# A change to a kernel

A Trainium2 kernel in raw Bass. Each change is traced through the code before it is run; then its result is given, and at the end why.

## The inputs

From the reference program:

~~~python
kernel_name = 'mk_flamingo_gated_d1_seqx_r8_8a1ce5'
~~~

The reference program's inputs, by name, type and shape:

~~~text
x: float32 [128, 64, 128]
ctx_1024: float32 [128, 64, 128]
g_xattn: float32 [1]
g_ffn: float32 [1]
L0_xattn_Wq: float32 [128, 128]
L0_xattn_Wk: float32 [128, 128]
L0_xattn_Wv: float32 [128, 128]
L0_xattn_Wp: float32 [128, 128]
L0_xattn_bp: float32 [128]
L0_ffn_gate_kernel: float32 [128, 8]
L0_ffn_w0_kernel: float32 [8, 128, 256]
L0_ffn_w1_kernel: float32 [8, 128, 256]
L0_ffn_wo_kernel: float32 [8, 256, 128]
~~~

## The kernel

This version passes the check below. Parts that the changes do not touch are left out, as marked.

~~~python
from contextlib import ExitStack
import concourse.bass as bass
from concourse import mybir
F32 = mybir.dt.float32
BF16 = mybir.dt.bfloat16
F32R = mybir.dt.float32r
U32 = mybir.dt.uint32
ALU = mybir.AluOpType
ACT = mybir.ActivationFunctionType
AX_X = mybir.AxisListType.X
P = 128
NB, S, D = 128, 64, 128
H, DH = 16, 8
NT = NB * S // P
PAIRS = H // 2
E, HID = 8, 256
ET = 2 * P
# ... lines 18 to 20 left out
ROW = D + 2
NET = 2 * NT * P // ET + E
NOWHERE = 2 * NT * P
EPS = 1e-5
SCALE = float(DH) ** -0.5
# ... lines 26 to 31 stand in the diff
        self.val = k if turn is None else unroll * turn + k
    @property
    def lap(self):
        return self.k // self.unroll + (0 if self.turn is None else self.turn)
    def buf(self, n):
        return self.k % n
# ... lines 38 to 42 left out
        self.first, self.last = -ahead, tiles - 1 + behind
        self.turns = (tiles - ahead - steady) // unroll
    def at(self, step, off):
        turn, u = step
        if turn is None:
            return Tile(self.unroll, None, u + off) if 0 <= u + off < self.tiles else None
        return Tile(self.unroll, turn, self.steady + u + off)
# ... lines 50 to 57 left out
ATTENTION = Pipeline(NT, behind=4, ahead=4, unroll=4, steady=9)
# ... lines 59 to 61 left out
def wait_for(eng, sem, t, back=0, per=1, part=None):
    v = per * (t.val - back) + (per if part is None else part + 1)
    if isinstance(v, int) and v <= 0:
        return
    eng.wait_ge(sem, v)
def wait_slot(eng, sems, t, per, back=0):
    v = per * (t.lap + 1 - back // t.unroll)
    if isinstance(v, int) and v <= 0:
        return
    eng.wait_ge(sems[t.buf(t.unroll)], v)
def carry(eng):
    eng.nop(nofuse=True)
def flamingo_block(nc, A, out):
# ... lines 75 to 82 stand in the diff
        cring = sb("cring", [P, 4, D])
        ident = sb("ident", [P, P])
# ... lines 85 to 91 stand in the diff
        gcol = sb("gcol", [P, 2])
        tg = sb("tg", [P, 2])
        bp = sb("bp", [P, D])
        bpg = sb("bpg", [P, D])
        mhalf = sb("mhalf", [P, 2])
        gatew = sb("gatew", [P, D])
        w01 = sb("w01", [P, E, 2, HID])
        wo = sb("wo", [P, E, 2, D])
        st1, st2 = sb("st1", [P, 2, 6]), sb("st2", [P, 2, 6])
        mv1, mv2 = sb("mv1", [P, 4, 2]), sb("mv2", [P, 2, 2])
        ve1, ve2 = sb("ve1", [P, 4]), sb("ve2", [P, 2, 1])
        rs1, rs2 = sb("rs1", [P, 4]), sb("rs2", [P, 2, 1])
        xn = sb("xn", [P, 2, D])
        xcT = sb("xcT", [P, 2, 2 * D])
# ... lines 106 to 117 stand in the diff
        zp = sb("zp", [P, 4, 2, ROW])
        zTs = sb("zTs", [P, 2, D])
        top = sb("top", [P, 4, 8])
        idx = sb("idx", [P, 4, 8], U32)
        idf = sb("idf", [P, 2, 2, 2])
        gap = sb("gap", [P, 2, 2])
        egap = sb("egap", [P, 2, 2])
        den2 = sb("den2", [P, 2])
        rden2 = sb("rden2", [P, 2])
        iot = sb("iot", [P, E])
        base = sb("base", [P, E])
        oh = sb("oh", [P, 2, 2, 2, E])
        chosen = sb("chosen", [P, 2, 2, E], BF16)
        before = sb("before", [P, 2, 2, E], BF16)
        place = sb("place", [P, 2, E])
        hit = sb("hit", [P, 2, 2, E])
        dest = sb("dest", [P, 2, 2, 2], U32)
# ... lines 135 to 154 stand in the diff
        st2_done, mv2_done, ve2_done, rs2_done = sem("st2_done"), sem("mv2_done"), sem("ve2_done"), sem("rs2_done")
        zn_done, z_ps, z_sb, lg_ps, lg_sb = sem("zn_done"), sem("z_ps"), sem("z_sb"), sem("lg_ps"), sem("lg_sb")
        kvr_done, z2_done, top_done, idf_done = sem("kvr_done"), sem("z2_done"), sem("top_done"), sem("idf_done")
        oh_done, gap_done, egap_done, chosen_done = sem("oh_done"), sem("gap_done"), sem("egap_done"), sem("chosen_done")
        before_done, place_ps, den2_done, rden2_done = sem("before_done"), sem("place_ps"), sem("den2_done"), sem("rden2_done")
        weight_done, place_done, hit_done, dest_done = sem("weight_done"), sem("place_done"), sem("hit_done"), sem("dest_done")
        tok_done, route_ready, pad_ready, spare_out = sem("tok_done"), sem("route_ready"), sem("pad_ready"), sem("spare_out")
        row_out = [sem(f"row_out{i}") for i in range(4)]
# ... lines 163 to 179 left out
        wcur = sb("wcur", [P, 2, 2, HID])
# ... lines 181 to 187 stand in the diff
        z_in = [sem(f"z_in{i}") for i in range(8)]
        y_out = [sem(f"y_out{i}") for i in range(8)]
# ... lines 190 to 193 left out
        def one(ap, t):
            return ap[:, t.val, :] if isinstance(t.val, int) else ap[:, bass.ds(t.val, 1), :].squeeze(1)
# ... lines 196 to 207 left out
        with nc.Block() as block:
            @block.sync
            def _(sp):
                def load(t):
# ... lines 212 to 215 left out
                    sp.dma_start(one(xres, t), one(x_d, t)).then_inc(tiles_in, 16)
                    sp.dma_start(cring[:, t.buf(4), :], one(c_d, t)).then_inc(tiles_in, 16)
                load(Tile(4, None, 0))
# ... lines 219 to 225 stand in the diff
                with sp.Fori(1, NT // 4) as turn:
                    for u in range(4):
                        load(Tile(4, turn, u))
                sp.dma_start(w01[:, :, 0, :], A["L0_ffn_w0_kernel"].rearrange("e d h -> d e h")).then_inc(experts_in, 16)
# ... lines 230 to 256 left out
                def combine_step(s):
                    if t := COMBINE.at(s, 0):
                        wait_for(sp, total_done, t, back=4)
                        carry(sp)
                        sp.dma_start(yy[:, t.buf(4), :, :, :].rearrange("p i j d -> p i (j d)"),
                                     r_d[:, bass.ds(t.val, 1), :, :].squeeze(1)).then_inc(y_in[t.buf(4)], 16)
                COMBINE.run(sp, combine_step)
            @block.tensor
# ... lines 265 to 361 stand in the diff
                    pe.wait_ge(n, NT)
# ... lines 363 to 369 stand in the diff
                        wait_slot(pe, z_in, t, 16)
                        wait_for(pe, ez_sb, t, back=2)
                        for h in range(2):
                            last = pe.transpose(psZ[t.buf(2)][:, h * P:(h + 1) * P], zin[:, t.buf(8), h, 0:D], ident[:, :])
# ... lines 374 to 395 left out
            def _(act):
# ... lines 397 to 401 left out
                act.dma_start(hmask[:, :], A["head_mask"]).then_inc(weights_in, 16)
# ... lines 403 to 460 stand in the diff
                for e in range(1, E, 2):
# ... lines 462 to 475 left out
                def combine_step(s):
                    if t := COMBINE.at(s, 0):
                        wait_for(act, total_done, t)
                        act.dma_start(o_c[:, bass.ds(t.val, 1), :, :].squeeze(1), xr_c[:, bass.ds(t.val, 1), :, :].squeeze(1)).then_inc(out_done, 16)
                COMBINE.run(act, combine_step)
# ... lines 481 to 512 stand in the diff
                        kv = psK[:, 0:2 * D].rearrange("p (a f) -> p a f", a=2)
                        cs = cosT[:, :].unsqueeze(1).broadcast_to([P, 2, D])
                        nc.vector.tensor_tensor(ropA[:, t.buf(2), :].rearrange("p (a f) -> p a f", a=2), kv, cs, ALU.mult)
                        swapped = psK[:, 0:2 * D].rearrange("p (a f o) -> p a f o", a=2, o=2)[:, :, :, ::-1]
# ... lines 517 to 535 stand in the diff
                        nc.vector.tensor_scalar(xn[:, t.buf(2), :], one(xres, t), mv1[:, t.buf(4), 0:1],
                                                rs1[:, t.buf(4):t.buf(4) + 1], ALU.subtract, ALU.mult).then_inc(xn_done, 1)
                    if t := pair:
                        wait_for(dve, hit_done, t)
                        for i in (1, 0):
                            wait_slot(dve, row_out, t + -i, 32, back=4)
                        with nc.allow_low_precision(reason="a row's number: whole and below 2**24"):
                            nc.vector.tensor_reduce(dest[:, q, :, :], hit[:, :, :, :], AX_X, ALU.add).then_inc(dest_done, 2)
                        wait_for(dve, rden2_done, t)
# ... lines 545 to 617 stand in the diff
                dve.wait_ge(table_step, 1)
                nc.vector.tensor_tensor(padrow[:, :], cnt[:, :], base[:, :], ALU.add).then_inc(table_step, 1)
# ... lines 620 to 667 left out
            def _(pool):
                nc.gpsimd.memset(ident[:, :], 0.0).then_inc(ident_ready, 1)
                pool.wait_ge(ident_ready, 1)
                nc.gpsimd.affine_select(out=ident[:, :], in_=ident[:, :], compare_op=ALU.not_equal, fill=1.0, base=0,
                                        pattern=[[-1, P]], channel_multiplier=1).then_inc(ident_ready, 1)
# ... lines 673 to 679 stand in the diff
                               allow_small_or_imprecise_dtypes=True).then_inc(route_ready, 1)
                nc.gpsimd.iota(base[:, :], pattern=[[CAP, E]], base=0, channel_multiplier=0,
# ... lines 682 to 694 left out
                def attention_step(s):
                    if t := ATTENTION.at(s, 2):
                        wait_for(pool, rope_done, t)
                        wait_for(pool, kT_ps, t, back=2)
# ... lines 699 to 711 stand in the diff
                        wait_for(pool, weight_done, pair)
                        wait_for(pool, tok_done, pair)
                        wait_for(pool, z2_done, t)
                        carry(pool)
                        for j in range(2):
# ... lines 717 to 729 stand in the diff
                        wait_for(pool, xn_done, t, back=3)
                        carry(pool)
# ... lines 732 to 741 stand in the diff
                        nc.gpsimd.tensor_tensor(before[:, q, 1, :], before[:, q, 0, :], chosen[:, q, 0, :], ALU.add).then_inc(before_done, 1)
                        wait_for(pool, before_done, t, back=1)
                        wait_for(pool, place_ps, t, back=2)
# ... lines 745 to 784 left out
~~~

## The check

Each version is built for the chip and then run in the instruction-level simulator with its race detector on. The run must end, and the outputs must be finite and agree with the reference within bounds. A version can fail by a data race, a semaphore race, a deadlock, NaN or inf, wrong values, a read of memory that it has not written, or a refusal by the build. The simulator fills memory that was never written with NaN and refuses most reads of bytes that still belong to an earlier tile.

## Change 1, to the kernel above

~~~diff
--- before.py
+++ after.py
@@ -26,6 +26,7 @@
 VW = 2 * (DH + 1)
 VPAD = 64
 VROW = (PAIRS - 1) * VW + VPAD
+HALF = H // 2 * S
 class Tile:
     def __init__(self, unroll, turn, k):
         self.unroll, self.turn, self.k = unroll, turn, k
@@ -75,8 +76,8 @@
     with ExitStack() as ctx:
         def sb(name, shape, dt=F32):
             return ctx.enter_context(nc.sbuf_tensor(name, shape, dt))
-        def ps(name):
-            return ctx.enter_context(nc.psum_tensor(name, [P, 512], F32))
+        def ps(name, banks=1):
+            return ctx.enter_context(nc.psum_tensor(name, [P, banks, 512] if banks > 1 else [P, 512], F32))
         def sem(name):
             return ctx.enter_context(nc.semaphore(name))
         xres = sb("xres", [P, NT, D])
@@ -85,7 +86,6 @@
         minus = sb("minus", [P, P], F32R)
         wnat = sb("wnat", [P, 4, D])
         wT = sb("wT", [P, 4, D])
-        wperm = sb("wperm", [P, D])
         cosT = sb("cosT", [P, D])
         sinT = sb("sinT", [P, D])
         hmask = sb("hmask", [P, 4])
@@ -106,12 +106,12 @@
         ropA = sb("ropA", [P, 2, 2 * D])
         ropB = sb("ropB", [P, 2, 2 * D])
         kvr = sb("kvr", [P, 2, 2 * D])
-        qblk = sb("qblk", [P, 2, 2, 4, S])
-        kfull = sb("kfull", [P, 2, 4, D])
+        qT = sb("qT", [P, 2, D])
+        kmask = sb("kmask", [P, 2, 4, D])
         v9 = sb("v9", [P, 4, 2, VROW])
-        ex = sb("ex", [P, 2, 2, 512])
-        mx = sb("mx", [P, 2, PAIRS], F32R)
-        pT = sb("pT", [P, 2, 2, 512])
+        ex = sb("ex", [P, 2, 2, HALF])
+        mx = sb("mx", [P, H], F32R)
+        pT = sb("pT", [P, 2, 2, HALF])
         rden = sb("rden", [P, H])
         on = sb("on", [P, 2, D])
         oT = sb("oT", [P, 2, D])
@@ -135,20 +135,19 @@
         tokid = sb("tokid", [P, NT, 2], U32)
         lower = sb("lower", [P, P], BF16)
         allone = sb("allone", [P, P], BF16)
-        psS = [ps("psS0"), ps("psS1")]
-        psP = [ps("psP0"), ps("psP1")]
+        psH = [ps("psH0", 2), ps("psH1", 2)]
         psX = ps("psX")
         psK = ps("psK")
         psO = ps("psO")
         psG = ps("psG")
         weights_in, experts_in, tiles_in = sem("weights_in"), sem("experts_in"), sem("tiles_in")
         ident_ready, zero_ready, ones_ready = sem("ident_ready"), sem("zero_ready"), sem("ones_ready")
-        wp_ready, minus_ready = sem("wp_ready"), sem("minus_ready")
+        minus_ready = sem("minus_ready")
         wT_ps, wT_sb, tanh_ready, bias_ready = sem("wT_ps"), sem("wT_sb"), sem("tanh_ready"), sem("bias_ready")
         st1_done, mv1_done, ve1_done, rs1_done = sem("st1_done"), sem("mv1_done"), sem("ve1_done"), sem("rs1_done")
         xn_done, xb_done, xc_ps, xc_sb = sem("xn_done"), sem("xb_done"), sem("xc_ps"), sem("xc_sb")
         q_ps, kv_ps, q_sb, rope_done = sem("q_ps"), sem("kv_ps"), sem("q_sb"), sem("rope_done")
-        v9_done, kT_ps, kT_sb = sem("v9_done"), sem("kT_ps"), sem("kT_sb")
+        v9_done, kT_ps, k_sb = sem("v9_done"), sem("kT_ps"), sem("k_sb")
         s_ps, mx_done, shift_ps, exp_done = sem("s_ps"), sem("mx_done"), sem("shift_ps"), sem("exp_done")
         p_ps, p_sb, pv_ps, rden_done, on_done = sem("p_ps"), sem("p_sb"), sem("pv_ps"), sem("rden_done"), sem("on_done")
         oT_ps, oT_sb, attn_ps, x1_done = sem("oT_ps"), sem("oT_sb"), sem("attn_ps"), sem("x1_done")
@@ -181,7 +180,8 @@
         hs = sb("hs", [P, 2, 2 * ET])
         hm = sb("hm", [P, 2, 2, ET])
         ys = sb("ys", [P, 8, 2, D])
-        psA, psB, psZ, psY = psS, psP, [psX, psK], [psO, psG]
+        psA, psB = [psH[0][:, 0, :], psH[0][:, 1, :]], [psH[1][:, 0, :], psH[1][:, 1, :]]
+        psZ, psY = [psX, psK], [psO, psG]
         count_ps, table_step, filled, e_const = sem("count_ps"), sem("table_step"), sem("filled"), sem("e_const")
         ez_ps, ez_sb, a_ps, b_ps, silu_done, h_done = sem("ez_ps"), sem("ez_sb"), sem("a_ps"), sem("b_ps"), sem("silu_done"), sem("h_done")
         y_ps, y_sb, warm_done, w_done = sem("y_ps"), sem("y_sb"), sem("warm_done"), sem("w_done")
@@ -219,7 +219,7 @@
                 for n, w in enumerate(("L0_xattn_Wq", "L0_xattn_Wk", "L0_xattn_Wv", "L0_xattn_Wp")):
                     sp.dma_start(wnat[:, n, :], A[w]).then_inc(weights_in, 16)
                 load(Tile(4, None, 1))
-                sp.wait_ge(zero_ready, 4)
+                sp.wait_ge(zero_ready, 3)
                 sp.dma_start(gatew[:, 0:E], A["L0_ffn_gate_kernel"]).then_inc(weights_in, 16)
                 for t in range(2, 4):
                     load(Tile(4, None, t))
@@ -265,97 +265,94 @@
             def _(pe):
                 pe.wait_ge(weights_in, 16 * 11)
                 pe.wait_ge(ident_ready, 2)
-                pe.wait_ge(wp_ready, 2)
                 for n in range(4):
-                    last = pe.transpose(psS[0][:, n * D:(n + 1) * D], wnat[:, n, :] if n < 3 else wperm[:, :], ident[:, :])
+                    last = pe.transpose(psH[0][:, 0, n * D:(n + 1) * D], wnat[:, n, :], ident[:, :])
                 last.then_inc(wT_ps, 1)
                 pe.wait_ge(wT_sb, 2)
                 pe.wait_ge(ones_ready, 1)
                 pe.wait_ge(minus_ready, 1)
                 pe.wait_ge(route_ready, 5)
                 def attention_step(s):
-                    def scores(b):
+                    def scores(h):
                         if t := ATTENTION.at(s, 1):
-                            if b == 0:
-                                wait_for(pe, kT_sb, t)
+                            if h == 0:
+                                wait_for(pe, k_sb, t)
                                 wait_for(pe, q_sb, t)
-                            wait_for(pe, exp_done, t, back=1, per=2, part=b)
-                            for jp in range(2):
-                                last = pe.matmul(psS[b][:, jp * 256:(jp + 1) * 256],
-                                                 qblk[:, t.buf(2), b, 2 * jp:2 * jp + 2, :].rearrange("p j q -> p (j q)"),
-                                                 kfull[:, t.buf(2), :, b * S:(b + 1) * S], start=(jp == 0), stop=False,
-                                                 skip_group_check=True)
+                            wait_for(pe, p_sb, t, back=1, per=2, part=h)
+                            for b in range(2):
+                                for g in (2 * h, 2 * h + 1):
+                                    r, c = slice(32 * g, 32 * g + 32), slice(b * S, (b + 1) * S)
+                                    last = pe.matmul(psH[h][c, g % 2, 0:256], qT[r, t.buf(2), c], kmask[r, t.buf(2), :, c],
+                                                     start=True, stop=False, skip_group_check=True)
                             last.then_inc(s_ps, 1)
-                    def shift(b):
+                    def shift(h):
                         if t := ATTENTION.at(s, 1):
-                            wait_for(pe, mx_done, t, per=2, part=b)
-                            pe.matmul(psS[b][:, :], minus[:, :], mx[:, b, :].unsqueeze(2).broadcast_to([P, PAIRS, S]),
-                                      start=False, stop=True, skip_group_check=True).then_inc(shift_ps, 1)
-                    def attend():
-                        if t := ATTENTION.at(s, 0):
-                            wait_for(pe, v9_done, t, per=4)
-                            wait_for(pe, oT_sb, t, back=1)
-                            wait_for(pe, p_sb, t, per=2, part=1)
-                            for n in range(PAIRS):
-                                g, jp, hp = n // 4, n // 2 % 2, n % 2
-                                o = (2 * jp + g) * P + hp * S
-                                for b in range(2):
-                                    last = pe.matmul(psO[b * S:(b + 1) * S, n * VW:n * VW + VPAD],
-                                                     pT[:, t.buf(2), b, o:o + S],
-                                                     v9[:, t.buf(4), b, n * VW:n * VW + VPAD], start=True, stop=True)
-                            last.then_inc(pv_ps, 1)
+                            wait_for(pe, mx_done, t, per=2, part=h)
+                            for g in (2 * h, 2 * h + 1):
+                                last = pe.matmul(psH[h][:, g % 2, 0:256], minus[:, :],
+                                                 mx[:, 4 * g:4 * g + 4].unsqueeze(2).broadcast_to([P, 4, S]),
+                                                 start=False, stop=True, skip_group_check=True)
+                            last.then_inc(shift_ps, 1)
+                    def turn(h):
+                        if t := ATTENTION.at(s, 1):
+                            wait_for(pe, exp_done, t, per=2, part=h)
+                            for n in range(4):
+                                o = 256 + n % 2 * P
+                                last = pe.transpose(psH[h][:, n // 2, o:o + P], ex[:, t.buf(2), h, n * P:(n + 1) * P], ident[:, :])
+                            last.then_inc(p_ps, 1)
                     scores(0)
-                    if t := ATTENTION.at(s, -2):
-                        wait_for(pe, zn_done, t)
-                        wait_for(pe, lg_sb, t, back=1)
-                        if n := ATTENTION.at(s, -1):
-                            wait_for(pe, x1_done, n, back=1)
-                        if (n := ATTENTION.at(s, -3)) and n.buf(2):
-                            wait_for(pe, place_done, n)
-                        pe.transpose(psG[:, P:2 * P], zp[:, t.buf(4), 0, 0:D], ident[:, :]).then_inc(z_ps, 1)
-                    if t := ATTENTION.at(s, -1):
-                        wait_for(pe, on_done, t)
-                        pe.transpose(psO[:, 384:512], on[:, t.buf(2), :], ident[:, :]).then_inc(oT_ps, 1)
                     scores(1)
-                    if t := ATTENTION.at(s, -2):
-                        wait_for(pe, z_sb, t)
-                        pe.matmul(psG[:, 256:384], zTs[:, t.buf(2), :], gatew[:, :], start=True, stop=True).then_inc(lg_ps, 1)
-                    if t := ATTENTION.at(s, -1):
-                        wait_for(pe, oT_sb, t)
-                        pe.matmul(psG[:, 0:D], oT[:, t.buf(2), :], wT[:, 3, :], start=True, stop=True).then_inc(attn_ps, 1)
-                    if t := ATTENTION.at(s, 0):
-                        for b in range(2):
-                            wait_for(pe, exp_done, t, per=2, part=b)
-                            wait_for(pe, p_sb, t, back=1, per=2, part=b)
-                            for n in range(4):
-                                last = pe.transpose(psP[b][:, n * P:(n + 1) * P],
-                                                    ex[:, t.buf(2), b, n * P:(n + 1) * P], ident[:, :])
-                            last.then_inc(p_ps, 1)
-                    if t := ATTENTION.at(s, 2):
-                        wait_for(pe, kvr_done, t)
-                        pe.transpose(psK[:, 256:384], kvr[:, t.buf(2), 0:D], ident[:, :]).then_inc(kT_ps, 1)
-                    shift(0)
+                    if t := ATTENTION.at(s, 0):
+                        wait_for(pe, v9_done, t, per=4)
+                        wait_for(pe, x1_done, t, back=1)
+                        wait_for(pe, p_sb, t, per=2, part=1)
+                        for n in range(PAIRS):
+                            for b in range(2):
+                                o = n % 4 * P + b * S
+                                last = pe.matmul(psO[b * S:(b + 1) * S, n * VW:n * VW + VPAD], pT[:, t.buf(2), n // 4, o:o + S],
+                                                 v9[:, t.buf(4), b, n * VW:n * VW + VPAD], start=True, stop=True)
+                        last.then_inc(pv_ps, 1)
+                    if (t := ATTENTION.at(s, -2)) and t.buf(2):
+                        q = t.buf(4) // 2
+                        wait_for(pe, chosen_done, t)
+                        wait_for(pe, before_done, t)
+                        wait_for(pe, lg_sb, t)
+                        pe.matmul(psG[:, 384:384 + 2 * E], lower[:, :], chosen[:, q, :, :], start=True, stop=False)
+                        pe.matmul(psG[:, 384:384 + 2 * E], allone[:, :], before[:, q, :, :], start=False, stop=True).then_inc(place_ps, 2)
                     if t := ATTENTION.at(s, 3):
                         wait_for(pe, xn_done, t)
                         wait_for(pe, tiles_in, t, per=32)
                         wait_for(pe, q_sb, t, back=1)
                         pe.transpose(psX[:, 0:P], xn[:, t.buf(2), :], ident[:, :])
                         pe.transpose(psX[:, P:2 * P], cring[:, t.buf(4), :], ident[:, :]).then_inc(xc_ps, 1)
+                    shift(0)
+                    if t := ATTENTION.at(s, 2):
+                        wait_for(pe, kvr_done, t)
+                        pe.transpose(psK[:, 256:384], kvr[:, t.buf(2), 0:D], ident[:, :]).then_inc(kT_ps, 1)
                     shift(1)
-                    attend()
+                    if t := ATTENTION.at(s, 0):
+                        wait_for(pe, on_done, t)
+                        pe.transpose(psO[:, 256:384], on[:, t.buf(2), :], ident[:, :]).then_inc(oT_ps, 1)
+                    turn(0)
                     if t := ATTENTION.at(s, 3):
                         wait_for(pe, xc_sb, t)
                         pe.matmul(psX[:, 2 * P:3 * P], wT[:, 0, :], xcT[:, t.buf(2), 0:P], start=True, stop=True).then_inc(q_ps, 1)
-                        wait_for(pe, kT_sb, t, back=1)
+                    if t := ATTENTION.at(s, -1):
+                        wait_for(pe, zn_done, t)
+                        wait_for(pe, lg_sb, t, back=1)
+                        if (n := ATTENTION.at(s, -2)) and n.buf(2):
+                            wait_for(pe, place_done, n)
+                        pe.transpose(psG[:, P:2 * P], zp[:, t.buf(4), 0, 0:D], ident[:, :]).then_inc(z_ps, 1)
+                    if t := ATTENTION.at(s, 0):
+                        wait_for(pe, oT_sb, t)
+                        pe.matmul(psO[:, 384:512], oT[:, t.buf(2), :], wT[:, 3, :], start=True, stop=True).then_inc(attn_ps, 1)
+                    turn(1)
+                    if t := ATTENTION.at(s, 3):
+                        wait_for(pe, k_sb, t, back=1)
                         pe.matmul(psK[:, 0:2 * D], xcT[:, t.buf(2), P:2 * P], wT[:, 1:3, :], start=True, stop=True).then_inc(kv_ps, 1)
-                    if (t := ATTENTION.at(s, -2)) and t.buf(2):
-                        q = t.buf(4) // 2
-                        wait_for(pe, chosen_done, t)
-                        wait_for(pe, before_done, t)
-                        if n := ATTENTION.at(s, -1):
-                            wait_for(pe, x1_done, n)
-                        pe.matmul(psG[:, 384:384 + 2 * E], lower[:, :], chosen[:, q, :, :], start=True, stop=False)
-                        pe.matmul(psG[:, 384:384 + 2 * E], allone[:, :], before[:, q, :, :], start=False, stop=True).then_inc(place_ps, 2)
+                    if t := ATTENTION.at(s, -1):
+                        wait_for(pe, z_sb, t)
+                        pe.matmul(psG[:, 256:384], zTs[:, t.buf(2), :], gatew[:, :], start=True, stop=True).then_inc(lg_ps, 1)
                 ATTENTION.run(pe, attention_step)
                 pe.wait_ge(before_done, NT)
                 for n in (place_done, lg_sb, x1_done):
@@ -363,7 +360,7 @@
                 pe.matmul(psG[:, 0:E], allone[:, :], before[:, 0, 0, :], start=True, stop=True).then_inc(count_ps, 1)
                 pe.wait_ge(experts_in, 16 * (2 + E))
                 pe.wait_ge(table_step, 12)
-                for n, per in ((exp_done, 2), (p_sb, 2), (q_sb, 1), (kT_sb, 1), (oT_sb, 1)):
+                for n, per in ((exp_done, 2), (p_sb, 2), (q_sb, 1), (k_sb, 1), (oT_sb, 1)):
                     pe.wait_ge(n, per * NT)
                 def experts_step(s):
                     if t := EXPERTS.at(s, 2):
@@ -403,58 +400,59 @@
                 act.wait_ge(weights_in, 16 * 11)
                 nc.scalar.activation(tg[:, :], gcol[:, :], ACT.Tanh).then_inc(tanh_ready, 1)
                 act.wait_ge(wT_ps, 1)
-                nc.scalar.copy(wT[:, 0:3, :], psS[0][:, 0:3 * D].rearrange("p (a b) -> p a b", a=3)).then_inc(wT_sb, 1)
+                nc.scalar.copy(wT[:, 0:3, :], psH[0][:, 0, 0:3 * D].rearrange("p (a b) -> p a b", a=3)).then_inc(wT_sb, 1)
                 act.wait_ge(tanh_ready, 1)
-                nc.scalar.activation(wT[:, 3, :], psS[0][:, 3 * D:4 * D], ACT.Copy, scale=tg[:, 0:1]).then_inc(wT_sb, 1)
-                act.wait_ge(zero_ready, 4)
+                nc.scalar.activation(wT[:, 3, :], psH[0][:, 0, 3 * D:4 * D], ACT.Copy, scale=tg[:, 0:1]).then_inc(wT_sb, 1)
+                act.wait_ge(zero_ready, 3)
                 def attention_step(s):
-                    def exponentials(b):
+                    def exponentials(h):
                         if t := ATTENTION.at(s, 1):
-                            wait_for(act, shift_ps, t, per=2, part=b)
+                            wait_for(act, shift_ps, t, per=2, part=h)
                             wait_for(act, p_ps, t, back=2, per=2)
-                            nc.scalar.activation(ex[:, t.buf(2), b, :], psS[b][:, :], ACT.Exp, scale=SCALE).then_inc(exp_done, 1)
-                    if t := ATTENTION.at(s, -2):
-                        wait_for(act, z_ps, t)
-                        wait_for(act, lg_ps, t, back=2)
-                        nc.scalar.copy(zTs[:, t.buf(2), :], psG[:, P:2 * P]).then_inc(z_sb, 1)
-                    if t := ATTENTION.at(s, -1):
-                        wait_for(act, oT_ps, t)
-                        wait_for(act, attn_ps, t, back=2)
-                        nc.scalar.copy(oT[:, t.buf(2), :], psO[:, 384:512]).then_inc(oT_sb, 1)
-                    if t := ATTENTION.at(s, -2):
-                        nc.scalar.copy(zp[:, t.buf(4), 1, 0:D], zp[:, t.buf(4), 0, 0:D]).then_inc(z2_done, 1)
-                    if t := ATTENTION.at(s, 2):
+                            nc.scalar.activation(ex[:, t.buf(2), h, :].rearrange("p (g c) -> p g c", g=2), psH[h][:, :, 0:256],
+                                                 ACT.Exp, scale=SCALE).then_inc(exp_done, 1)
+                    def probabilities(h):
+                        if t := ATTENTION.at(s, 1):
+                            wait_for(act, p_ps, t, per=2, part=h)
+                            wait_for(act, pv_ps, t, back=2)
+                            nc.scalar.copy(pT[:, t.buf(2), h, :].rearrange("p (g c) -> p g c", g=2),
+                                           psH[h][:, :, 256:512]).then_inc(p_sb, 1)
+                    if (t := ATTENTION.at(s, -2)) and t.buf(2):
+                        wait_for(act, gap_done, t)
+                        wait_for(act, weight_done, t, back=4)
+                        nc.scalar.activation(egap[:, t.buf(4) // 2, :], gap[:, t.buf(4) // 2, :], ACT.Exp).then_inc(egap_done, 2)
+                    if t := ATTENTION.at(s, 1):
                         wait_for(act, kvr_done, t)
                         wait_for(act, pv_ps, t, back=4)
                         for b in range(2):
                             for c in range(2):
                                 src = kvr[b * S:(b + 1) * S, t.buf(2), D:2 * D] \
-                                    .rearrange("p (g c r w) -> p g c r w", g=2, c=2, w=DH)[:, :, c, :, :]
+                                    .rearrange("p (n c w) -> p n c w", c=2, w=DH)[:, :, c, :]
                                 dst = v9[c * S:(c + 1) * S, t.buf(4), b, 0:PAIRS * VW] \
-                                    .rearrange("p (g r c w) -> p g r c w", g=2, c=2, w=DH + 1)[:, :, :, c, 0:DH]
+                                    .rearrange("p (n c w) -> p n c w", c=2, w=DH + 1)[:, :, c, 0:DH]
                                 nc.scalar.copy(dst, src).then_inc(v9_done, 1)
-                    if t := ATTENTION.at(s, 0):
-                        for b in range(2):
-                            wait_for(act, p_ps, t, per=2, part=b)
-                            wait_for(act, pv_ps, t, back=2)
-                            nc.scalar.copy(pT[:, t.buf(2), b, :], psP[b][:, :]).then_inc(p_sb, 1)
-                    exponentials(0)
                     if t := ATTENTION.at(s, 3):
                         wait_for(act, xc_ps, t)
                         wait_for(act, kv_ps, t, back=2)
                         nc.scalar.copy(xcT[:, t.buf(2), :], psX[:, 0:2 * P]).then_inc(xc_sb, 1)
-                    if t := ATTENTION.at(s, 2):
-                        wait_for(act, kT_ps, t)
+                    exponentials(0)
+                    exponentials(1)
+                    if t := ATTENTION.at(s, 0):
+                        wait_for(act, oT_ps, t)
+                        wait_for(act, attn_ps, t, back=2)
+                        nc.scalar.copy(oT[:, t.buf(2), :], psO[:, 256:384]).then_inc(oT_sb, 1)
+                    probabilities(0)
+                    if t := ATTENTION.at(s, -1):
+                        wait_for(act, z_ps, t)
+                        wait_for(act, lg_ps, t, back=2)
+                        nc.scalar.copy(zTs[:, t.buf(2), :], psG[:, P:2 * P]).then_inc(z_sb, 1)
+                    if t := ATTENTION.at(s, 3):
+                        wait_for(act, q_ps, t)
                         wait_for(act, s_ps, t, back=2, per=2)
-                        for g in range(4):
-                            r = slice(32 * g, 32 * g + 32)
-                            last = nc.scalar.copy(kfull[r, t.buf(2), g, :], psK[r, 256:384])
-                        last.then_inc(kT_sb, 1)
-                    exponentials(1)
-                    if (t := ATTENTION.at(s, -2)) and t.buf(2):
-                        wait_for(act, gap_done, t)
-                        wait_for(act, weight_done, t, back=4)
-                        nc.scalar.activation(egap[:, t.buf(4) // 2, :], gap[:, t.buf(4) // 2, :], ACT.Exp).then_inc(egap_done, 2)
+                        nc.scalar.copy(qT[:, t.buf(2), :], psX[:, 2 * P:3 * P]).then_inc(q_sb, 1)
+                    probabilities(1)
+                    if t := ATTENTION.at(s, -1):
+                        nc.scalar.copy(zp[:, t.buf(4), 1, 0:D], zp[:, t.buf(4), 0, 0:D]).then_inc(z2_done, 1)
                 ATTENTION.run(act, attention_step)
                 nc.scalar.activation(warm[:, :], tg[:, 0:1], ACT.Silu).then_inc(warm_done, 1)
                 act.wait_ge(table_step, 2)
@@ -481,32 +479,29 @@
                 act.wait_ge(out_done, 16 * (NT // CHUNK))
             @block.vector
             def _(dve):
-                nc.vector.memset(kfull[:, :, :, :], 0.0).then_inc(zero_ready, 1)
                 nc.vector.memset(v9[:, :, :, :], 0.0).then_inc(zero_ready, 1)
                 nc.vector.memset(gatew[:, :], 0.0).then_inc(zero_ready, 1)
                 nc.vector.memset(mhalf[:, :], -0.5).then_inc(zero_ready, 1)
-                dve.wait_ge(zero_ready, 4)
+                dve.wait_ge(zero_ready, 3)
                 ones = v9[:, :, :, 0:PAIRS * VW].rearrange("p u b (n w) -> p (u b) n w", w=VW)
                 nc.vector.memset(ones[0:S, :, :, DH], 1.0)
                 nc.vector.memset(ones[S:P, :, :, VW - 1], 1.0).then_inc(ones_ready, 1)
                 dve.wait_ge(weights_in, 16 * 11)
-                for g in range(2):
-                    nc.vector.tensor_copy(wperm[:, g * 64:(g + 1) * 64].rearrange("p (r c w) -> p r c w", r=4, c=2),
-                                          wnat[:, 3, g * 64:(g + 1) * 64].rearrange("p (c r w) -> p r c w", r=4, c=2)).then_inc(wp_ready, 1)
                 dve.wait_ge(tanh_ready, 1)
                 nc.vector.tensor_scalar(bpg[:, :], bp[:, :], tg[:, 0:1], None, ALU.mult).then_inc(bias_ready, 1)
                 dve.wait_ge(ident_ready, 2)
                 nc.vector.tensor_scalar(minus[:, :], ident[:, :], -1.0, None, ALU.mult).then_inc(minus_ready, 1)
                 dve.wait_ge(route_ready, 5)
                 def attention_step(s):
-                    pair = t if (t := ATTENTION.at(s, -3)) and t.buf(2) else None
-                    if t := pair:
-                        q, r = t.buf(4) // 2, slice(t.buf(4) - 1, t.buf(4) + 1)
-                        wait_for(dve, place_ps, t)
-                        nc.vector.tensor_tensor(place[:, :, :], psG[:, 384:384 + 2 * E].rearrange("p (u e) -> p u e", u=2),
-                                                base[:, :].unsqueeze(1).broadcast_to([P, 2, E]), ALU.add).then_inc(place_done, 2)
-                        wait_for(dve, egap_done, t)
-                        nc.vector.tensor_scalar(den2[:, :], egap[:, q, :], 1.0, None, ALU.add).then_inc(den2_done, 2)
+                    def maxima(h):
+                        if t := ATTENTION.at(s, 1):
+                            wait_for(dve, s_ps, t, per=2, part=h)
+                            wait_for(dve, shift_ps, t, back=1, per=2, part=h)
+                            nc.vector.tensor_reduce(mx[:, 8 * h:8 * h + 8].rearrange("p (g n) -> p g n", g=2),
+                                                    psH[h][:, :, 0:256].rearrange("p g (n k) -> p g n k", k=S),
+                                                    AX_X, ALU.max).then_inc(mx_done, 1)
+                    pair = t if (t := ATTENTION.at(s, -2)) and t.buf(2) else None
+                    choice = t if (t := ATTENTION.at(s, -1)) and t.buf(2) else None
                     if t := ATTENTION.at(s, 2):
                         wait_for(dve, kv_ps, t)
                         wait_for(dve, kvr_done, t, back=2)
@@ -517,19 +512,39 @@
                         sn = sinT[:, :].rearrange("p (f o) -> p f o", o=2).unsqueeze(1).broadcast_to([P, 2, D // 2, 2])
                         nc.vector.tensor_tensor(ropB[:, t.buf(2), :].rearrange("p (a f o) -> p a f o", a=2, o=2),
                                                 swapped, sn, ALU.mult).then_inc(rope_done, 1)
+                    maxima(0)
+                    maxima(1)
                     if t := pair:
+                        wait_for(dve, place_ps, t)
+                        nc.vector.tensor_tensor(place[:, :, :], psG[:, 384:384 + 2 * E].rearrange("p (u e) -> p u e", u=2),
+                                                base[:, :].unsqueeze(1).broadcast_to([P, 2, E]), ALU.add).then_inc(place_done, 2)
+                    if t := ATTENTION.at(s, 0):
+                        wait_for(dve, pv_ps, t)
+                        wait_for(dve, oT_ps, t, back=2)
+                        o = psO[:, 0:PAIRS * VW].rearrange("p (h w) -> p h w", w=DH + 1)
+                        nc.vector.reciprocal(rden[:, :], o[:, :, DH]).then_inc(rden_done, 1)
+                        wait_for(dve, rden_done, t)
+                        nc.vector.tensor_tensor(on[:, t.buf(2), :].rearrange("p (h w) -> p h w", w=DH), o[:, :, 0:DH],
+                                                rden[:, :].unsqueeze(2).broadcast_to([P, H, DH]), ALU.mult).then_inc(on_done, 1)
+                    if t := ATTENTION.at(s, -1):
+                        wait_for(dve, rs2_done, t)
+                        wait_slot(dve, row_out, t, 32, back=4)
+                        nc.vector.tensor_scalar(zp[:, t.buf(4), 0, 0:D], one(xres, t), mv2[:, t.buf(2), 0:1],
+                                                rs2[:, t.buf(2), :], ALU.subtract, ALU.mult).then_inc(zn_done, 1)
+                    if t := ATTENTION.at(s, 2):
+                        wait_for(dve, kT_ps, t)
+                        wait_for(dve, s_ps, t, back=2, per=2)
+                        nc.vector.tensor_tensor(kmask[:, t.buf(2), :, :], psK[:, 256:384].unsqueeze(1).broadcast_to([P, 4, D]),
+                                                hmask[:, :].unsqueeze(2).broadcast_to([P, 4, D]), ALU.mult).then_inc(k_sb, 1)
+                    if t := pair:
+                        q, r = t.buf(4) // 2, slice(t.buf(4) - 1, t.buf(4) + 1)
+                        wait_for(dve, egap_done, t)
+                        nc.vector.tensor_scalar(den2[:, :], egap[:, q, :], 1.0, None, ALU.add).then_inc(den2_done, 2)
                         wait_for(dve, place_done, t)
                         nc.vector.tensor_tensor(hit[:, :, :, :], oh[:, q, :, :, :],
                                                 place[:, :, :].unsqueeze(2).broadcast_to([P, 2, 2, E]), ALU.mult).then_inc(hit_done, 2)
                         wait_for(dve, den2_done, t)
                         nc.vector.reciprocal(rden2[:, :], den2[:, :]).then_inc(rden2_done, 2)
-                    if t := ATTENTION.at(s, 2):
-                        wait_for(dve, q_ps, t)
-                        wait_for(dve, s_ps, t, back=2, per=2)
-                        nc.vector.tensor_tensor(qblk[:, t.buf(2), :, :, :],
-                                                psX[:, 2 * P:3 * P].rearrange("p (b q) -> p b q", b=2).unsqueeze(2).broadcast_to([P, 2, 4, S]),
-                                                hmask[:, :].unsqueeze(1).unsqueeze(3).broadcast_to([P, 2, 4, S]),
-                                                ALU.mult).then_inc(q_sb, 1)
                     if t := ATTENTION.at(s, 3):
                         wait_for(dve, rs1_done, t)
                         wait_for(dve, xc_ps, t, back=2)
@@ -545,73 +560,49 @@
                         nc.vector.tensor_scalar(zp[:, r, 0, D + 1], rden2[:, :], tg[:, 1:2], None, ALU.mult).then_inc(weight_done, 1)
                         nc.vector.scalar_tensor_tensor(out=zp[:, r, 1, D + 1], in0=rden2[:, :], scalar=tg[:, 1:2],
                                                        in1=egap[:, q, :], op0=ALU.mult, op1=ALU.mult).then_inc(weight_done, 1)
-                    def maxima(b):
-                        if t := ATTENTION.at(s, 1):
-                            wait_for(dve, s_ps, t, per=2, part=b)
-                            wait_for(dve, shift_ps, t, back=1, per=2, part=b)
-                            nc.vector.tensor_reduce(mx[:, b, :], psS[b][:, :].rearrange("p (n k) -> p n k", k=S),
-                                                    AX_X, ALU.max).then_inc(mx_done, 1)
-                    maxima(0)
                     if (u := ATTENTION.at(s, 4)) and not u.buf(2):
                         wait_for(dve, tiles_in, u + 1, per=32)
                         wait_for(dve, mv1_done, u, back=1)
                         for t in (u, u + 1):
                             carry(dve)
                             nc.vector.bn_stats(st1[:, t.buf(2), :], one(xres, t)).then_inc(st1_done, 1)
-                    maxima(1)
-                    if t := ATTENTION.at(s, -1):
+                    if t := ATTENTION.at(s, 0):
                         wait_for(dve, attn_ps, t)
                         wait_for(dve, xb_done, t)
-                        nc.vector.tensor_tensor(one(xres, t), psG[:, 0:D], one(xres, t), ALU.add).then_inc(x1_done, 1)
-                    if t := ATTENTION.at(s, -2):
-                        wait_for(dve, lg_ps, t)
-                        carry(dve)
-                        nc.vector.max(top[:, t.buf(4), :], psG[:, 256:256 + E]).then_inc(top_done, 1)
-                    if t := ATTENTION.at(s, -1):
-                        wait_for(dve, x1_done, t)
-                        carry(dve)
-                        nc.vector.bn_stats(st2[:, t.buf(2), :], one(xres, t)).then_inc(st2_done, 1)
-                    if t := ATTENTION.at(s, -2):
-                        wait_for(dve, top_done, t)
-                        carry(dve)
-                        nc.vector.max_index(idx[:, t.buf(4), :], top[:, t.buf(4), :], psG[:, 256:256 + E]).then_inc(lg_sb, 1)
-                    if t := ATTENTION.at(s, -1):
-                        wait_for(dve, st2_done, t)
-                        carry(dve)
-                        nc.vector.bn_aggr(mv2[:, t.buf(2), :], st2[:, t.buf(2), :]).then_inc(mv2_done, 1)
+                        nc.vector.tensor_tensor(one(xres, t), psO[:, 384:512], one(xres, t), ALU.add).then_inc(x1_done, 1)
                     if (u := ATTENTION.at(s, 4)) and not u.buf(2):
                         for t in (u, u + 1):
                             wait_for(dve, st1_done, t)
                             carry(dve)
                             nc.vector.bn_aggr(mv1[:, t.buf(4), :], st1[:, t.buf(2), :]).then_inc(mv1_done, 1)
-                    choice = t if (t := ATTENTION.at(s, -2)) and t.buf(2) else None
+                    if t := ATTENTION.at(s, 0):
+                        wait_for(dve, x1_done, t)
+                        carry(dve)
+                        nc.vector.bn_stats(st2[:, t.buf(2), :], one(xres, t)).then_inc(st2_done, 1)
+                    if t := ATTENTION.at(s, -1):
+                        wait_for(dve, lg_ps, t)
+                        carry(dve)
+                        nc.vector.max(top[:, t.buf(4), :], psG[:, 256:256 + E]).then_inc(top_done, 1)
+                    if t := ATTENTION.at(s, 0):
+                        wait_for(dve, st2_done, t)
+                        carry(dve)
+                        nc.vector.bn_aggr(mv2[:, t.buf(2), :], st2[:, t.buf(2), :]).then_inc(mv2_done, 1)
+                    if t := ATTENTION.at(s, -1):
+                        wait_for(dve, top_done, t)
+                        carry(dve)
+                        nc.vector.max_index(idx[:, t.buf(4), :], top[:, t.buf(4), :], psG[:, 256:256 + E]).then_inc(lg_sb, 1)
                     if t := choice:
                         q, r = t.buf(4) // 2, slice(t.buf(4) - 1, t.buf(4) + 1)
+                        wait_for(dve, egap_done, t, back=4)
+                        nc.vector.tensor_tensor(gap[:, q, :], top[:, r, 1], top[:, r, 0], ALU.subtract).then_inc(gap_done, 2)
                         wait_for(dve, lg_sb, t)
                         nc.vector.tensor_copy(idf[:, q, :, :], idx[:, r, 0:2]).then_inc(idf_done, 2)
-                        wait_for(dve, egap_done, t, back=4)
-                        nc.vector.tensor_tensor(gap[:, q, :], top[:, r, 1], top[:, r, 0], ALU.subtract).then_inc(gap_done, 2)
-                    if t := choice:
                         wait_for(dve, idf_done, t)
                         nc.vector.tensor_tensor(oh[:, q, :, :, :], iot[:, :].unsqueeze(1).unsqueeze(1).broadcast_to([P, 2, 2, E]),
                                                 idf[:, q, :, :].unsqueeze(3).broadcast_to([P, 2, 2, E]), ALU.is_equal).then_inc(oh_done, 2)
-                    if t := choice:
                         wait_for(dve, oh_done, t)
                         wait_for(dve, place_ps, t, back=4)
                         nc.vector.tensor_tensor(chosen[:, q, :, :], oh[:, q, :, 0, :], oh[:, q, :, 1, :], ALU.add).then_inc(chosen_done, 2)
-                    if t := ATTENTION.at(s, -1):
-                        wait_for(dve, rs2_done, t)
-                        wait_slot(dve, row_out, t, 32, back=4)
-                        nc.vector.tensor_scalar(zp[:, t.buf(4), 0, 0:D], one(xres, t), mv2[:, t.buf(2), 0:1],
-                                                rs2[:, t.buf(2), :], ALU.subtract, ALU.mult).then_inc(zn_done, 1)
-                    if t := ATTENTION.at(s, 0):
-                        wait_for(dve, pv_ps, t)
-                        wait_for(dve, oT_ps, t, back=2)
-                        o = psO[:, 0:PAIRS * VW].rearrange("p (h w) -> p h w", w=DH + 1)
-                        nc.vector.reciprocal(rden[:, :], o[:, :, DH]).then_inc(rden_done, 1)
-                        wait_for(dve, rden_done, t)
-                        nc.vector.tensor_tensor(on[:, t.buf(2), :].rearrange("p (h w) -> p h w", w=DH), o[:, :, 0:DH],
-                                                rden[:, :].unsqueeze(2).broadcast_to([P, H, DH]), ALU.mult).then_inc(on_done, 1)
                 ATTENTION.run(dve, attention_step)
                 dve.wait_ge(count_ps, 1)
                 nc.vector.tensor_copy(cnt[:, :], psG[:, 0:E]).then_inc(table_step, 1)
@@ -673,7 +664,7 @@
                 nc.gpsimd.memset(allone[:, :], 1.0).then_inc(route_ready, 1)
                 nc.gpsimd.memset(before[:, :, :, :], 0.0).then_inc(route_ready, 1)
                 pool.wait_ge(route_ready, 2)
-                pool.wait_ge(zero_ready, 4)
+                pool.wait_ge(zero_ready, 3)
                 pool.wait_ge(ones_ready, 1)
                 pool.wait_ge(bias_ready, 1)
                 nc.gpsimd.iota(iot[:, :], pattern=[[1, E]], base=0, channel_multiplier=0,
@@ -699,13 +690,6 @@
                         wait_for(pool, v9_done, t, back=2, per=4)
                         nc.gpsimd.tensor_tensor(kvr[:, t.buf(2), :], ropA[:, t.buf(2), :], ropB[:, t.buf(2), :],
                                                 ALU.add).then_inc(kvr_done, 1)
-                    if (t := ATTENTION.at(s, -3)) and t.buf(2):
-                        r = slice(t.buf(4) - 1, t.buf(4) + 1)
-                        src = tokid[:, t.val - 1:t.val + 1, :] if isinstance(t.val, int) else tokid[:, bass.ds(t.val - 1, 2), :]
-                        for i in (1, 0):
-                            wait_slot(pool, row_out, t + -i, 32, back=4)
-                        carry(pool)
-                        nc.gpsimd.tensor_copy(zp[:, r, :, D].bitcast(U32), src).then_inc(tok_done, 2)
                     if t := ATTENTION.at(s, -4):
                         pair = t + (0 if t.buf(2) else 1)
                         wait_for(pool, dest_done, pair)
@@ -717,13 +701,16 @@
                             nc.gpsimd.indirect_dma_start(
                                 lists, bass.IndirectOffsetOnAxis(ap=dest[:, t.buf(4) // 2, t.buf(2), j:j + 1], axis=0),
                                 zp[:, t.buf(4), j, :], None).then_inc(row_out[t.buf(4)], 16)
-                    if t := ATTENTION.at(s, -1):
-                        wait_for(pool, mv2_done, t)
+                    if t := ATTENTION.at(s, 3):
+                        wait_for(pool, xn_done, t)
+                        nc.gpsimd.tensor_tensor(one(xres, t), one(xres, t), bpg[:, :], ALU.add).then_inc(xb_done, 1)
+                    if (t := ATTENTION.at(s, -2)) and t.buf(2):
+                        r = slice(t.buf(4) - 1, t.buf(4) + 1)
+                        src = tokid[:, t.val - 1:t.val + 1, :] if isinstance(t.val, int) else tokid[:, bass.ds(t.val - 1, 2), :]
+                        for i in (1, 0):
+                            wait_slot(pool, row_out, t + -i, 32, back=4)
                         carry(pool)
-                        nc.gpsimd.tensor_scalar(ve2[:, t.buf(2), :], mv2[:, t.buf(2), 1:2], EPS, None, ALU.add).then_inc(ve2_done, 1)
-                        wait_for(pool, ve2_done, t)
-                        wait_for(pool, zn_done, t, back=2)
-                        nc.gpsimd.tensor_tensor(rs2[:, t.buf(2), :], ve2[:, t.buf(2), :], mhalf[:, 0:1], ALU.pow).then_inc(rs2_done, 1)
+                        nc.gpsimd.tensor_copy(zp[:, r, :, D].bitcast(U32), src).then_inc(tok_done, 2)
                     if (t := ATTENTION.at(s, 4)) and not t.buf(2):
                         r = slice(t.buf(4), t.buf(4) + 2)
                         wait_for(pool, mv1_done, t + 1)
@@ -732,10 +719,14 @@
                         nc.gpsimd.tensor_scalar(ve1[:, r], mv1[:, r, 1], EPS, None, ALU.add).then_inc(ve1_done, 2)
                         wait_for(pool, ve1_done, t + 1)
                         nc.gpsimd.tensor_tensor(rs1[:, r], ve1[:, r], mhalf[:, :], ALU.pow).then_inc(rs1_done, 2)
-                    if t := ATTENTION.at(s, 3):
-                        wait_for(pool, xn_done, t)
-                        nc.gpsimd.tensor_tensor(one(xres, t), one(xres, t), bpg[:, :], ALU.add).then_inc(xb_done, 1)
-                    if (t := ATTENTION.at(s, -2)) and t.buf(2):
+                    if t := ATTENTION.at(s, 0):
+                        wait_for(pool, mv2_done, t)
+                        carry(pool)
+                        nc.gpsimd.tensor_scalar(ve2[:, t.buf(2), :], mv2[:, t.buf(2), 1:2], EPS, None, ALU.add).then_inc(ve2_done, 1)
+                        wait_for(pool, ve2_done, t)
+                        wait_for(pool, zn_done, t, back=2)
+                        nc.gpsimd.tensor_tensor(rs2[:, t.buf(2), :], ve2[:, t.buf(2), :], mhalf[:, 0:1], ALU.pow).then_inc(rs2_done, 1)
+                    if (t := ATTENTION.at(s, -1)) and t.buf(2):
                         q = t.buf(4) // 2
                         wait_for(pool, chosen_done, t)
                         wait_for(pool, before_done, t, back=2)
~~~

### Trace

**Step 1: the hunks in order.**
- `HALF = H // 2 * S` = 8·64 = 512.
- `ps(name, banks=1)` may make `[P, 2, 512]`.
- `wperm` is removed.
- `qblk`/`kfull` become `qT [P,2,128]` and `kmask [P,2,4,128]`. `mx` becomes `[P,16]`. `ex`/`pT` are indexed by half.
- `psS`, `psP` become `psH[0..1]`, two banks each. `wp_ready` goes, and `kT_sb` is renamed `k_sb`.
- Expert aliases `psA`, `psB` now point into `psH`.
- SP waits `zero_ready` 3 instead of 4.
- PE: scores, shift, turn, attend, place, xc, kT, oT, q, z, attn, kv and lg are reordered, several with new offsets. The epilogue waits on `k_sb`.
- ACT: exponentials and probabilities by half; `q_sb` moves here; v9 goes to offset 1 and natural head order; oT, zTs and zp move.
- Pool: tok, rs2 and before move one offset earlier; xb moves up.

**Step 2: PSUM space and setup counts.** `psH` takes 2·2 banks, and psX, psK, psO and psG take four, so 8 of 8. `zero_ready` now has three increments (v9, gatew, mhalf), and SP, ACT, DVE and Pool all wait for 3. Both sides of `wp_ready` are gone. The setup transposes write `psH[0][:, 0, n*D:(n+1)*D]`, 512 columns in one bank, and ACT reads the same slices after `wT_ps`. These agree.

**Step 3: do the scores keep row tiles apart?** For h=0, g=0 reads partitions 0:32 and writes bank 0; g=1 reads 32:64 and writes bank 1. For h=1, g=2 and 3 write banks 0 and 1 of `psH[1]`. The two values of b put 64 output partitions at 0 or 64. The Trainium skill's PSUM page says two row tiles may not be in one bank at once; here each bank has a single row tile until the shift, which waits for `mx_done`. Each `start=True` clears only its bank and its two quadrants, so b=1 does not clear b=0. Here the 32-row operands start at 0/32/64/96 and the 64-partition outputs at 0 or 64, which are permitted positions.

**Step 4: head order.** Score column (g%2)·256 + j·64 + k of half h is head 8h+4(g%2)+j. `maxima` writes `mx[:, 8h:8h+8]` and shift reads `mx[:, 4g:4g+4]`, the same heads. Turn n puts heads 8h+2n and 8h+2n+1 on the partitions, at column 256 + n%2·128 of bank n//2. `pT` places it at n·128. Attend for pair n=5 reads `pT[..., 1, 128+b*64: ...]`, heads 10 and 11. v9's `"p (n c w)"` gives heads 2n+c, matching. `on` is in natural order, so an unpermuted `Wp` fits. The values close.

**Step 5: psO sharing.** Attend(t) waits `x1_done` of t-1; DVE reads after `pv_ps`; the `on` transpose waits `on_done`; ACT reads after `oT_ps`; the attn matmul waits `oT_sb`; DVE reads after `attn_ps`. That is a strict chain, so no two engines meet in this bank.

**Step 6: can the new PE order wait on itself?** Let T be the offset-0 tile of a step. New PE order: scores(T+1), attend(T), place(T-2), then
`wait_for(pe, xn_done, t)` with t=T+3, followed by the xc transposes; only then `shift(0)`, and then
`wait_for(pe, kvr_done, t)` and the transpose that does `.then_inc(kT_ps, 1)` for T+2.

DVE order in the same step: rope(T+2), maxima(T+1), place, reciprocal and on(T), zp(T-1), then
`wait_for(dve, kT_ps, t)` with t=T+2 before `kmask`. After that come the pair block and, under `ATTENTION.at(s, 3)`, the xn write of tile T+3 with `.then_inc(xn_done, 1)`.

PE therefore needs xn(T+3) before it issues kT(T+2), and DVE needs kT(T+2) before it issues xn(T+3). The printed lines form a cycle.

**Step 7: the cycle with numbers.** In the step T=-3, PE's offset 3 is tile 0: `xn_done`≥1. DVE has no offset-2 tile (-1), so it skips kmask and issues xn(0), and `xn_done`=1. PE does xc(0), q(0) and kv(0), giving `kv_ps`=1.

In the step T=-2, PE scores (tile -1), attend and place are absent. Offset 3 is tile 1: `v = 1*(1-0)+1 = 2`, so PE stops at `xn_done`≥2. DVE does rope(0) on `kv_ps`=1, and Pool makes kvr(0). Maxima, place, on and zp are absent. At offset 2, tile 0, DVE waits `kT_ps`≥1. The value is 0, as the only producer of kT(0) lies behind PE's wait. xn(1) lies behind DVE's wait. Neither moves.

**Step 8: can anything else break it?** Could `xn_done` reach 2 by another route? The printed increment of `xn_done` is the DVE one, once per tile. Is the old order safe for comparison? There the kT transpose preceded `shift(0)` and the xc transposes, and DVE had no wait on `kT_ps`: ACT took `kT_ps` for `kfull`. The change moved that consumer to DVE ahead of xn and moved xc ahead of kT, and together these close the loop. `Pipeline.run` is left out, but both engines pass the same s through `at`, so an offset names the same tile on each. Each engine has its own in-order instruction stream, so a blocked wait holds back what follows it. PE's reorder window only pulls weight loads forward and does not pass a wait.

**Step 9: remaining places, briefly.** `kmask` reuse waits `s_ps` back=2, per=2, so both halves of T are finished before its slot is rewritten. `qT` reuse waits the same count on ACT. Scores overwrite `psH[h]` after `p_sb` of the previous tile, which comes after its exponentials and turn. `probabilities` guards `pT` by `pv_ps` back=2. z(T-1) in psG waits `lg_sb` of T-2, and `place_done` when T-2 is odd. DVE issues that place before any wait on z. ACT's `kvr_done` for v9 at offset 1 was met in the previous step. None of these fails earlier.

**Step 10: weighing.** Nothing printed points to a refusal by the build; the 32-row by 64-column score tiles are the least usual operand, and their positions are allowed. No unordered access is seen in the steps before T=-2. The cycle is met in the third prologue step on every schedule, before any score is computed. The forecast is a hang: PE on `xn_done`≥2, DVE on `kT_ps`≥1.

Verdict before the run: it deadlocks (chance of passing: 4 in 100).

### Result

The version deadlocked.

~~~text
DeadlockException: Deadlock detected!
simulate(): machine quiescent with 14 timeline(s) still parked — deadlock:
  Core 0: PE waits for DVE, DVE waits for PE.
  The program has branches, so an instruction said to be still to come may never run.
  Core 0: PE is stuck at I-656 (EventSemaphore, just before kernel.py:326): xn_done (Sem115) is 1 and must be >= 2. DVE I-4188 (TensorScalarPtr, kernel.py:551) would add 1, but comes 1 instruction after I-4186, where DVE is stuck; 18 more instructions would add to it.
  Core 0: DVE is stuck at I-41
~~~

## Trying a fix

Steps 6 and 7 found it: PE parks on xn_done, 1 of 2, for tile 1; the DVE line due one instruction later adds it. The other DVE number is cut off. The repair must issue the kT transpose before PE's xn_done wait, keeping the DVE order.

~~~diff
--- before.py
+++ after.py
@@ -320,4 +320,7 @@
                         pe.matmul(psG[:, 384:384 + 2 * E], lower[:, :], chosen[:, q, :, :], start=True, stop=False)
                         pe.matmul(psG[:, 384:384 + 2 * E], allone[:, :], before[:, q, :, :], start=False, stop=True).then_inc(place_ps, 2)
+                    if t := ATTENTION.at(s, 2):
+                        wait_for(pe, kvr_done, t)
+                        pe.transpose(psK[:, 256:384], kvr[:, t.buf(2), 0:D], ident[:, :]).then_inc(kT_ps, 1)
                     if t := ATTENTION.at(s, 3):
                         wait_for(pe, xn_done, t)
@@ -327,7 +330,4 @@
                         pe.transpose(psX[:, P:2 * P], cring[:, t.buf(4), :], ident[:, :]).then_inc(xc_ps, 1)
                     shift(0)
-                    if t := ATTENTION.at(s, 2):
-                        wait_for(pe, kvr_done, t)
-                        pe.transpose(psK[:, 256:384], kvr[:, t.buf(2), 0:D], ident[:, :]).then_inc(kT_ps, 1)
                     shift(1)
                     if t := ATTENTION.at(s, 0):
~~~

The kT transpose no longer stands behind the `xn_done` wait; its own wait is for `kvr_done`, fed by rope before any DVE wait on `kT_ps`. Then `kmask` and xn can proceed and release PE. The previous step's kv matmul already waited for `k_sb`, so `psK` reuse stays ordered, and every count is unchanged. The remaining printed waits trace forward without a loop. The main risk is a race, wrong value or refusal in the rewritten attention that the early deadlock hid. Chance of passing: 82 in 100.

The patched version passed the check.

The pass confirms that issuing kT before PE's `xn_done` wait opens the loop, and that no second fault lay behind it in the simulator; the patched version was not run on a chip. This is a cure: the order changes and no wait is dropped. The xc transposes now stand behind `kvr_done`. By the printed lines, moving xn before `kmask` on DVE would also open this loop (not run).

## Why change 1 failed

Each engine runs its own stream, and a blocked wait holds what follows it, so an increment must not stand behind a wait that depends on that same increment through another engine. The queue order comes from the skill pages and the circular order from the code. Before the change, kT preceded the xc block on PE, and DVE never waited on `kT_ps`. A chip would hang too.

The trace in hindsight. The forecast was right. Step 6 decided it, by setting the PE order beside the DVE order, and step 7 named the prologue step and the values that PE's line of the message then showed. The message is cut off before it names DVE's semaphore; that it is `kT_ps` is read from the code, and the pass of the patch, which moves only the kT transpose, bears it out.

Steps 6 and 7 hold. Step 8 notes that `Pipeline.run` is left out, and the hang at the predicted value supports its reading. Steps 3 to 5, on row tiles, head order and psO, are not tested by the failing run, which stops before any score. The patched version leaves those lines unchanged and passed, which supports them in the simulator.

To carry over. When a change moves a consumer to another engine and also reorders a software pipeline, write down for each pair of engines which wait precedes which increment within one step, and test the first prologue step in which both tiles exist.
